# A change to a kernel

A Trainium2 kernel in Tile for eight cores. Each change is traced through the code before it is run; then its result is given, and at the end why.

## The inputs

From the reference program:

~~~python
kernel_name = 'mk_recurrent_d1_jaxref_r8_056844'
~~~

The reference program's inputs, by name, type and shape, before any split over the cores:

~~~text
L0_attn_x: bfloat16 [1, 2048, 128]
L0_attn_Wq: bfloat16 [128, 1024]
L0_attn_Wk: bfloat16 [128, 1024]
L0_attn_Wv: bfloat16 [128, 1024]
L0_attn_Wo: bfloat16 [1024, 128]
L0_attn_W_feat: bfloat16 [64, 128]
L0_ffn_Wr1: bfloat16 [128, 32]
L0_ffn_br1: bfloat16 [32]
L0_ffn_Wr2: bfloat16 [32, 8]
L0_ffn_br2: bfloat16 [8]
L0_ffn_Ws1: bfloat16 [128, 512]
L0_ffn_bs1: bfloat16 [512]
L0_ffn_Ws2: bfloat16 [512, 128]
L0_ffn_bs2: bfloat16 [128]
L0_ffn_We1: bfloat16 [8, 128, 512]
L0_ffn_be1: bfloat16 [8, 512]
L0_ffn_We2: bfloat16 [8, 512, 128]
L0_ffn_be2: bfloat16 [8, 128]
~~~

## The kernel

This version passes the check below.

~~~python
import ml_dtypes
import numpy as np
import concourse.bass as bass
import concourse.tile as tile
from concourse import mybir
F32 = mybir.dt.float32
BF16 = mybir.dt.bfloat16
ACT = mybir.ActivationFunctionType
ALU = mybir.AluOpType
AX = mybir.AxisListType
C8 = ("core_a", "core_b", "hbm")
def input_shard_spec():
    return {
        "L0_attn_x": (None, C8, None),
        "L0_attn_Wq": (None, C8),
        "L0_attn_Wk": (None, C8),
        "L0_attn_Wv": (None, C8),
    }
SCHEDULE = """
R0.b0 K0.b2 K1.b1 R0c.V K0c.V Q2.b0 K0s.V Q2c.V K1c.A Q0.b2 V0.b1 Q0c.V BR.G V0c.V A0 K1s.G Q0s.V B0
LX.A K3.b0 V1.b2 A0x.A Q2s.G B0x.A P0.G R1.b1 A1 A1x.A K3c.V R1c.V H0 Q1.b0 H0e.A R2.b1 V1c.V C0
R2c.V K3s.G Q1c.V Ra.V Rb.V C0x.A B1 Q3.b2 B1x.A Q1s.V K2.b0 P2.G Q3c.V H1 S01.b1 S01m.V C1 Rx.A
H1e.A C1x.A C2 K2c.V Q3s.G Rc.V H2 S00.b1 H2e.V C2x.A V2.b0 H3 Rd.V S10.b2 S00m.V S10m.V B3 C3 H3e.A
Re.V H4 P1.G V3.b1 V2c.V S11.b2 Y00.b0 H4e.V Rf.V B3x.A V3c.V K2s.G H5 A2 C3x.A Y00d.V S11m.V H5e.A
Y00r.V Ry.A Rg.V B2 A2x.A Y00u.V Rh.V H6 Y01.b1 H6e.V S31.b0 Ri.V Y01d.V P4.G Rj.V A3 B2x.A Y01r.V
S31m.V Y01u.V H7 P3.G H7e.V S30.b2 Y10.b0 P7.G R3.b1 A3x.A S30m.V H8 R3c.V F7 Y11.b2 Y10d.V H8e.V
Y11d.V LS.A Y10r.V G8.b1 H9 Y11r.V F3 H9e.A H10 F7x.A Y10u.V Y11u.V G8a.V T0.b0 H10e.V F3x.A P5.G
S20.b2 T0c.V T1.b1 H11 F0 H11e.V Y30.b0 F0x.A H12 S20m.V F2 Y20.b2 Y30d.V P6.G Y30r.V H12e.V Y30u.V
T1c.A H13 Y20d.V H13e.V F2x.A F4 H14 Y20r.V Y20u.V S21.b0 H14e.A S21m.V G0.b1 F4x.A G0a.V G2.b2
G2a.V Y21.b0 Y21d.V Y21r.V F5 Y31.b1 F6 Y31d.V Y21u.V Y31r.V G7.b2 F5x.A F6x.A Y31u.V T2.b0 T3.b1 F1
G7a.V T3c.V G3.b2 G6.b1 T2c.A G3a.V G6a.V XX G5.b0 G4.b2 F1x.A G5a.V G1.b1 G4a.V G1a.V W0.b0 W1.b2
g0.A m0.V g1.A m1.V a0.V END.V
"""
class InOrder:
    def __init__(self, tc, eng):
        self.tc, self.eng = tc, eng
    def __getattr__(self, name):
        fn = getattr(self.eng, name)
        def call(*args, **kwargs):
            return self.tc.keep_in_program_order(fn(*args, **kwargs))
        return call
def kernel(tc, ins, outs):
    nc = tc.nc
    pe, act_e, dve, pool = (InOrder(tc, e) for e in (nc.tensor, nc.scalar, nc.vector, nc.gpsimd))
    out = outs[0]
    x_in = ins["L0_attn_x"]
    groups = [list(range(8))]
    HD, NF, P, D = 64, 128, 128, 128
    V1 = HD + 1
    NC = 16
    zrow = nc.inline_tensor(np.zeros((1, 9, 512), ml_dtypes.bfloat16), name="zero_row")
    with tc.sbuf_pool(name="const", bufs=1) as cp, \
         tc.sbuf_pool(name="work", bufs=1) as wp, \
         tc.psum_pool(name="psum", bufs=1) as pp:
        def big(name="big"):
            return pp.tile([P, 2, 512], F32, name=name, tag="big", bufs=2)
        def small(shape, dt=F32, tag="b0"):
            return pp.tile(shape, dt, name=tag, tag=tag, bufs=1)
        xt = cp.tile([P, 2, D], BF16, name="xt")
        xs = [cp.tile([P, D], BF16, name=f"xs{t}") for t in range(2)]
        wq = cp.tile([P, P], BF16, name="wq")
        wk = cp.tile([P, P], BF16, name="wk")
        wv = cp.tile([P, P], BF16, name="wv")
        wf = cp.tile([P, NF], BF16, name="wf")
        w1 = cp.tile([P, 9, 512], BF16, name="w1")
        wl = cp.tile([P, 9, 512], BF16, name="wl")
        w1f = cp.tile([P, 9, 512], BF16, name="w1f")
        w2 = cp.tile([P, 9, 4, D], BF16, name="w2")
        wr1 = cp.tile([P, 32], BF16, name="wr1")
        br1b = cp.tile([32, 1], BF16, name="br1b")
        wr2b = cp.tile([33, 8], BF16, name="wr2b")
        b2 = cp.tile([9, D], BF16, name="b2")
        wo = cp.tile([P, 8, D], BF16, name="wo")
        We1 = ins["L0_ffn_We1"].rearrange("e c i -> c e i")
        We2 = ins["L0_ffn_We2"].rearrange("e (p j) c -> p e j c", j=4)
        def bcast(ap2d):
            return ap2d.broadcast_to([P] + list(ap2d.shape[1:]))
        Ws1 = ins["L0_ffn_Ws1"].rearrange("c (o i) -> c o i", o=1)
        def load_w1(eng, lo, hi):
            src = Ws1 if lo == 8 else We1[:, lo:hi, :]
            eng.dma_start(out=w1[1:P, lo:hi, :], in_=src[1:P])
            eng.dma_start(out=wl[1:P, lo:hi, :], in_=src[0:1].broadcast_to([P - 1, hi - lo, 512]))
        nc.sync.dma_start(out=xs[0][:], in_=x_in[0, 0:P, :])
        nc.scalar.dma_start(out=xs[1][:], in_=x_in[0, P:2 * P, :])
        load_w1(nc.sync, 8, 9)
        nc.sync.dma_start(out=w1[0:1, 8, :], in_=ins["L0_ffn_bs1"].rearrange("(o i) -> o i", o=1))
        nc.sync.dma_start(out=wk[:], in_=ins["L0_attn_Wk"][:, :])
        nc.sync.dma_start(out=wf[:], in_=ins["L0_attn_W_feat"].rearrange("(o p) f -> o p f", o=1).broadcast_to([2, 64, NF]))
        nc.sync.dma_start(out=wq[:], in_=ins["L0_attn_Wq"][:, :])
        nc.sync.dma_start(out=wv[:], in_=ins["L0_attn_Wv"][:, :])
        nc.sync.dma_start(out=wr1[:], in_=ins["L0_ffn_Wr1"][:, :])
        nc.sync.dma_start(out=br1b[:], in_=ins["L0_ffn_br1"].rearrange("(p o) -> p o", o=1))
        nc.sync.dma_start(out=wr2b[0:32, :], in_=ins["L0_ffn_Wr2"][:, :])
        nc.sync.dma_start(out=wr2b[32:33, :], in_=ins["L0_ffn_br2"].rearrange("(o e) -> o e", o=1))
        nc.sync.dma_start(out=wl[0:1, 0:8, :], in_=zrow[:, 0:8, :])
        nc.sync.dma_start(out=w1[0:1, 0:8, :], in_=ins["L0_ffn_be1"].rearrange("(o e) i -> o e i", o=1))
        load_w1(nc.sync, 0, 1)
        nc.sync.dma_start(out=b2[0:8, :], in_=ins["L0_ffn_be2"][:, :])
        nc.sync.dma_start(out=b2[8:9, :], in_=ins["L0_ffn_bs2"].rearrange("(o c) -> o c", o=1))
        nc.sync.dma_start(out=w2[:, 8], in_=ins["L0_ffn_Ws2"].rearrange("(p j) c -> p j c", j=4))
        for lo, hi in ((1, 3), (3, 5), (5, 8)):
            load_w1(nc.sync, lo, hi)
        nc.sync.dma_start(out=w2[:, 0:4], in_=We2[:, 0:4])
        nc.sync.dma_start(out=w2[:, 4:8], in_=We2[:, 4:8])
        nc.sync.dma_start(out=xt[:], in_=x_in[0].rearrange("(p t) d -> p t d", t=2))
        nc.sync.dma_start(out=wo[:], in_=ins["L0_attn_Wo"].rearrange("(b p) c -> p b c", p=P))
        zz = cp.tile([P, 512], BF16, name="zz")
        dve.memset(zz[:], 0.0)
        warm = big()
        def keep_warm(n, cols=256):
            for i in range(n):
                pe.matmul(warm[:, i % 2, 0:cols], zz[:, 0:P], zz[:, 0:cols], start=True, stop=True)
        keep_warm(6, 512)
        r1 = wp.tile([33, 256], F32, name="r1")
        wt = wp.tile([P, 2, 9], F32, name="wt")
        wtT = wp.tile([9, 256], BF16, name="wtT")
        epst = cp.tile([P, 1], F32, name="epst")
        dve.memset(epst[:], 1e-5)
        neg = cp.tile([P, NF], BF16, name="neg")
        dve.memset(neg[:], -0.5)
        dve.memset(r1[32:33, :], 1.0)
        dve.memset(wt[:, :, 8:9], 1.0)
        wsc = cp.tile([P, 1], F32, name="wsc")
        act_e.activation(wsc[:], epst[:], ACT.Sqrt)
        row = cp.tile([P, 2], F32, name="row")
        dve.memset(row[:, 0:1], 1.0)
        dve.memset(row[0:1, 0:1], 0.0)
        dve.memset(row[:, 1:2], 0.0)
        dve.memset(row[0:1, 1:2], 1.0)
        ones = cp.tile([P, P], F32, name="ones")
        pool.memset(ones[:], 1.0)
        ident = cp.tile([P, P], BF16, name="ident")
        pool.affine_select(out=ident[:], in_=ones[:], compare_op=ALU.is_equal, fill=0.0,
                                base=0, pattern=[[-1, P]], channel_multiplier=1)
        ident_f = cp.tile([P, P], F32, name="ident_f")
        pool.affine_select(out=ident_f[:], in_=ones[:], compare_op=ALU.is_equal, fill=0.0,
                                base=0, pattern=[[-1, P]], channel_multiplier=1)
        cm = cp.tile([P, 4, P], F32, name="cm")
        for i in range(4):
            pool.affine_select(out=cm[:, i, :], in_=ones[:], compare_op=ALU.is_ge, fill=0.0,
                                    base=0, pattern=[[1, P]], channel_multiplier=-1)
        vaug = wp.tile([P, NC, 2, V1], BF16, name="vaug")
        pool.memset(vaug[:, :, :, HD:V1], 1.0 / NF)
        def fold(e, eng):
            eng.tensor_tensor(out=w1f[:, e, :], in0=w1[:, e, :], in1=wl[:, e, :], op=ALU.subtract)
        pool.memset(wl[0:1, 8, :], 0.0)
        xnT = wp.tile([P, 256], BF16, name="xnT")
        xnF = wp.tile([P, 256], BF16, name="xnF")
        xlT = wp.tile([P, 256], BF16, name="xlT")
        xl = wp.tile([P, 2, D], BF16, name="xl")
        lns = []
        for t in range(2):
            xh = wp.tile([P, D], BF16, name=f"xh{t}")
            st = wp.tile([P, 6], F32, name=f"st{t}")
            mv = wp.tile([P, 2], F32, name=f"mv{t}")
            rs = wp.tile([P, 1], F32, name=f"rs{t}")
            lns.append((xh, st, mv, rs))
        for t, (xh, st, mv, rs) in enumerate(lns):
            dve.bn_stats(out=st[:], in_=xs[t][:])
            dve.bn_aggr(out=mv[:], in_=st[:])
            act_e.activation(rs[:], mv[:, 1:2], ACT.Sqrt, bias=epst[:])
        keep_warm(2)
        for t, (xh, st, mv, rs) in enumerate(lns):
            dve.reciprocal(rs[:], rs[:])
            dve.tensor_scalar(out=xh[:], in0=xs[t][:], scalar1=mv[:, 0:1], scalar2=rs[:], op0=ALU.subtract, op1=ALU.mult)
            tp = small([P, P], BF16, tag=f"b{t}")
            pe.transpose(tp[:], xh[:], ident[:])
            act_e.copy(xnT[:, t * P:(t + 1) * P], tp[:])
            keep_warm(1 + 2 * t)
        def low_part(t):
            xh, st, mv, rs = lns[t]
            xn = wp.tile([P, D], F32, name=f"xn{t}")
            dve.tensor_scalar(out=xn[:], in0=xs[t][:], scalar1=mv[:, 0:1], scalar2=rs[:], op0=ALU.subtract, op1=ALU.mult)
            dve.tensor_tensor(out=xl[:, t, :], in0=xn[:], in1=xh[:], op=ALU.subtract)
        fold(8, dve)
        low_part(0)
        dve.tensor_scalar(out=xnF[:], in0=xnT[:], scalar1=row[:, 0:1], scalar2=row[:, 1:2], op0=ALU.mult, op1=ALU.add)
        low_part(1)
        XA = [wp.tile([P, 8, P], BF16, name=f"XA{u}") for u in range(2)]
        with tc.collective(replica_groups=groups, shared_outs=[x[:] for x in XA], sems=2) as cc:
            incs = [cc.remote_dma_broadcast_einops(XA[u][:], xnT[:, u * P:(u + 1) * P], remote_sem=cc.sems[u], repeat="R p f -> S p R f") for u in range(2)]
            for u in range(2):
                cc.wait_inc(cc.sems[u], incs[u], acquire=[XA[u][:]])
        br1f = cp.tile([32, 1], F32, name="br1f")
        wr2f = cp.tile([33, 8], F32, name="wr2f")
        facc = wp.tile([P, 2, D], F32, name="facc")
        acts = {}
        tiles = {}
        def ffn1(e):
            ps = tiles["F", e] = big()
            psv = ps[:].rearrange("p a (b n) -> p (a b) n", b=2)
            for j in range(4):
                pe.matmul(psv[:, j, :], w1f[:, e, :].rearrange("p (m j) -> p j m", j=4)[:, j, :], xnF[:], start=True, stop=True)
        def ffn1_act(e):
            ps = tiles.pop(("F", e))
            act = acts[e] = wp.tile([P, 4, 256], BF16, name=f"act{e}")
            act_e.activation(act[:], ps[:].rearrange("p a (b n) -> p (a b) n", b=2), ACT.Silu)
        def ffn2(e, bank):
            act = acts[e]
            po = tiles["G", e] = small([P, 2, D], tag=bank)
            for t in range(2):
                if e == 8:
                    pe.matmul(po[:, t, :], wtT[:, t * P:(t + 1) * P], b2[:], start=True, stop=False)
                for j in range(4):
                    pe.matmul(po[:, t, :], act[:, j, t::2], w2[:, e, j, :], start=(e != 8 and j == 0), stop=(j == 3))
        def ffn2_acc(e):
            po = tiles.pop(("G", e))
            if e == 8:
                dve.tensor_copy(facc[:], po[:])
                return
            for t in range(2):
                dve.scalar_tensor_tensor(out=facc[:, t, :], in0=po[:, t, :], scalar=wt[:, t, e:e + 1], in1=facc[:, t, :], op0=ALU.mult, op1=ALU.add)
        ffn1(8)
        ffn1_act(8)
        def rt(nm, n=8):
            return wp.tile([P, 2, n], F32, name=nm)
        L, m8, dd, ex, pg, ge, us = (rt(n) for n in ("L", "m8", "dd", "ex", "pg", "ge", "us"))
        sm, ss = rt("sm", 1), rt("ss", 1)
        b8 = [P, 2, 8]
        def router(step, bank):
            def pst(shape, dt=F32):
                tiles["R"] = small(shape, dt, tag=bank)
                return tiles["R"]
            if step == "0":
                ps = pst([P, 2, P], BF16)
                for t in range(2):
                    pe.transpose(ps[:, t, :], xl[:, t, :], ident[:])
            elif step == "0c":
                dve.tensor_copy(xlT[:].rearrange("c (t p) -> c t p", t=2), tiles["R"][:])
            elif step == "1":
                ps = pst([32, 256])
                pe.matmul(ps[:], wr1[:], xnT[:], start=True, stop=False)
                pe.matmul(ps[:], wr1[:], xlT[:], start=False, stop=True)
            elif step == "1c":
                dve.tensor_scalar(out=r1[0:32, :], in0=tiles["R"][:], scalar1=br1f[:], scalar2=0.0, op0=ALU.add, op1=ALU.max)
            elif step == "2":
                lg = pst([P, 2, 8])
                for t in range(2):
                    pe.matmul(lg[:, t, :], r1[:, t::2], wr2f[:], start=True, stop=True)
            elif step == "2c":
                dve.tensor_copy(L[:], tiles["R"][:])
            elif step == "a":
                for t in range(2):
                    dve.max(out=m8[:, t, :], in_=L[:, t, :])
            elif step == "b":
                dve.tensor_tensor(out=dd[:], in0=L[:], in1=m8[:, :, 0:1].broadcast_to(b8), op=ALU.subtract)
                dve.tensor_tensor(out=ge[:], in0=L[:], in1=m8[:, :, 1:2].broadcast_to(b8), op=ALU.is_ge)
            elif step == "x":
                act_e.activation(ex[:], dd[:], ACT.Exp)
            elif step == "c":
                dve.reduce_sum(sm[:], ex[:], axis=AX.X)
            elif step == "d":
                dve.reciprocal(sm[:], sm[:])
            elif step == "e":
                dve.tensor_tensor(out=pg[:], in0=ex[:], in1=sm[:].broadcast_to(b8), op=ALU.mult)
            elif step == "f":
                dve.tensor_tensor(out=pg[:], in0=pg[:], in1=sm[:].broadcast_to(b8), op=ALU.subtract)
            elif step == "y":
                act_e.activation(us[:], pg[:], ACT.Exp, scale=0.5)
            elif step == "g":
                dve.tensor_tensor(out=us[:], in0=us[:], in1=ge[:], op=ALU.mult)
            elif step == "h":
                dve.reduce_sum(ss[:], us[:], axis=AX.X)
            elif step == "i":
                dve.reciprocal(ss[:], ss[:])
            elif step == "j":
                dve.tensor_tensor(out=wt[:, :, 0:8], in0=us[:], in1=ss[:].broadcast_to(b8), op=ALU.mult)
            elif step == "3":
                ps = pst([9, 256])
                for t in range(2):
                    pe.transpose(ps[:, t * P:(t + 1) * P], wt[:, t, :], ident_f[:])
            elif step == "3c":
                dve.tensor_copy(wtT[:], tiles["R"][:])
        def tokens(g):
            return XA[g % 2][:].rearrange("c r s -> c (r s)")[:, (g // 2) * 512:(g // 2 + 1) * 512]
        def chunk(g, i):
            return 8 * (g // 2) + 2 * i + g % 2
        G4 = 4
        kb = wp.tile([P, G4, 512], BF16, name="kb")
        ks = wp.tile([P, G4, 512], BF16, name="ks")
        qb = wp.tile([P, G4, 512], BF16, name="qb")
        qs = wp.tile([P, G4, 512], BF16, name="qs")
        kp = wp.tile([P, G4, 2, 4, NF], BF16, name="kp")
        kpT = wp.tile([P, G4, 2, 512], BF16, name="kpT")
        qpT = wp.tile([P, G4, 2, 512], BF16, name="qpT")
        sc = wp.tile([P, NC, 2, P], BF16, name="sc")
        Pf = wp.tile([P, NC, 2, V1], BF16, name="Pf")
        yb = wp.tile([P, NC, 2, HD], BF16, name="yb")
        YT = wp.tile([P, 8, 256], BF16, name="YT")
        pS = pp.tile([P, 2, V1], F32, name="pS")
        R = [slice(0, 64), slice(64, 128)]
        dn = wp.tile([P, NC, 2, 1], F32, name="dn")
        yall = wp.tile([P, 8, 256], BF16, name="yall")
        gs = wp.tile([P, 2, D], F32, name="gs")
        res = [wp.tile([P, D], BF16, name=f"res{t}") for t in range(2)]
        pr = wp.tile([P, 2, D], F32, name="pr")
        engines = {"A": act_e, "V": dve, "G": pool}
        def copy(eng, dst, src, scale=None):
            if eng == "A":
                act_e.copy(dst, src) if scale is None else act_e.mul(dst, src, scale)
            elif scale is None:
                engines[eng].tensor_copy(dst, src)
            else:
                engines[eng].tensor_scalar(out=dst, in0=src, scalar1=scale, scalar2=None, op0=ALU.mult)
        def proj(kind, G, what, arg):
            w, b, s = {"K": (wk, kb, ks), "Q": (wq, qb, qs)}[kind]
            if what == "":
                ps = tiles[kind, G] = small([P, 512], tag=arg)
                pe.matmul(ps[:], w[:], tokens(G), start=True, stop=True)
            elif what == "c":
                copy(arg, b[:, G, :], tiles.pop((kind, G))[:])
            else:
                if arg == "A":
                    act_e.activation(s[:, G, :], b[:, G, :], ACT.Square)
                else:
                    engines[arg].tensor_tensor(out=s[:, G, :], in0=b[:, G, :], in1=b[:, G, :], op=ALU.mult)
        def vproj(G, what, arg):
            if what == "":
                ps = tiles["V", G] = small([P, 4, P], tag=arg)
                for i in range(4):
                    pe.matmul(ps[:, i, :], tokens(G)[:, i * P:(i + 1) * P], wv[:], start=True, stop=True)
            else:
                ps = tiles.pop(("V", G))
                copy(arg, vaug[:, 4 * G:4 * G + 4, :, 0:HD], ps[:].rearrange("p i (a e) -> p i a e", a=2), 1.0 / NF)
        def feat_k(G, what):
            if what == "":
                ps = tiles["A", G] = big()
                psv = ps[:].rearrange("p a (i f) -> p a i f", i=4)
                for i in range(4):
                    tk = slice(i * P, (i + 1) * P)
                    for a in range(2):
                        pe.matmul(psv[:, a, i, :], kb[R[a], G, tk], wf[R[a], :], start=True, stop=False)
                    for a in range(2):
                        pe.matmul(psv[:, a, i, :], ks[R[a], G, tk], neg[R[a], :], start=False, stop=True)
            else:
                act_e.activation(kp[:, G], tiles.pop(("A", G))[:].rearrange("p a (i f) -> p a i f", i=4), ACT.Exp)
        def feat_T(kind, G, what):
            b, s, f = {"B": (kb, ks, kpT), "C": (qb, qs, qpT)}[kind]
            if what == "":
                ps = tiles[kind, G] = big()
                for a in range(2):
                    pe.matmul(ps[:, a, :], wf[R[a], :], b[R[a], G, :], start=True, stop=False)
                for a in range(2):
                    pe.matmul(ps[:, a, :], neg[R[a], :], s[R[a], G, :], start=False, stop=True)
            else:
                act_e.activation(f[:, G], tiles.pop((kind, G))[:], ACT.Exp)
        def scores(G, h, what, arg):
            if what == "":
                ps = tiles["S", G, h] = small([P, 2, 2, P], tag=arg)
                for i in range(2):
                    tk = slice((2 * h + i) * P, (2 * h + i + 1) * P)
                    for a in range(2):
                        pe.matmul(ps[:, i, a, :], kpT[:, G, a, tk], qpT[:, G, a, tk], start=True, stop=True)
            else:
                c = 4 * G + 2 * h
                ps = tiles.pop(("S", G, h))
                dve.tensor_tensor(out=sc[:, c:c + 2], in0=ps[:], in1=cm[:].rearrange("p (i a) k -> p i a k", i=2), op=ALU.mult)
        def chain(c, what, arg):
            if what == "":
                g, i = 2 * (c // 8) + c % 2, c % 8 // 2
                for a in range(2):
                    pe.matmul(pS[:, a, :], kp[:, g, a, i, :], vaug[:, 4 * g + i, a, :], start=(c == 0 and a == 0), stop=True, skip_group_check=True)
            else:
                copy(arg, Pf[:, c + 1], pS[:])
        def yout(G, h, what, arg):
            c0 = 4 * G + 2 * h
            d = dn[:, c0:c0 + 2]
            if what == "":
                ps = tiles["Y", G, h] = small([P, 2, 2, V1], tag=arg)
                for i in range(2):
                    c, q = chunk(G, 2 * h + i), c0 + i
                    tk = slice((2 * h + i) * P, (2 * h + i + 1) * P)
                    for a in range(2):
                        pe.matmul(ps[:, i, a, :], sc[:, q, a, :], vaug[:, q, a, :], start=True, stop=(c == 0))
                        if c > 0:
                            pe.matmul(ps[:, i, a, :], qpT[:, G, a, tk], Pf[:, c, a, :], start=False, stop=True)
            elif what == "d":
                dve.tensor_scalar(out=d, in0=tiles["Y", G, h][:, :, :, HD:V1], scalar1=1e-6, scalar2=None, op0=ALU.add)
            elif what == "r":
                dve.reciprocal(d, d)
            else:
                ps = tiles.pop(("Y", G, h))
                dve.tensor_tensor(out=yb[:, c0:c0 + 2], in0=ps[:, :, :, 0:HD], in1=d.broadcast_to([P, 2, 2, HD]), op=ALU.mult)
        def ytr(G, what, arg):
            if what == "":
                ps = tiles["T", G] = small([P, 4, P], BF16, tag=arg)
                for i in range(4):
                    pe.transpose(ps[:, i, :], yb[:, 4 * G + i].rearrange("p a e -> p (a e)"), ident[:])
            else:
                v, u = G // 2, G % 2
                copy(arg, YT[:, 4 * v:4 * v + 4, u * P:(u + 1) * P], tiles.pop(("T", G))[:])
        def exchange():
            with tc.collective(replica_groups=groups, shared_outs=[yall[:]], sems=1) as cc:
                (recv,) = cc.sems
                inc = cc.remote_dma_broadcast_einops(yall[:], YT[:], remote_sem=recv, rearrange="R P S F -> S P R F")
                cc.wait_inc(recv, inc, acquire=[yall[:]])
        def wout(t, bank):
            pw = tiles["W", t] = small([P, D], tag=bank)
            for hp in range(8):
                pe.matmul(pw[:], yall[:, hp, t::2], wo[:, hp, :], start=(hp == 0), stop=(hp == 7))
        def finish(step, t):
            if step == "g":
                act_e.activation(gs[:, t, :], facc[:, t, :], ACT.Silu)
            elif step == "m":
                dve.tensor_tensor(out=pr[:, t, :], in0=tiles["W", t][:], in1=gs[:, t, :], op=ALU.mult)
            else:
                dve.tensor_tensor(out=res[t][:], in0=pr[:, t, :], in1=xt[:, t, :], op=ALU.add)
        for token in SCHEDULE.split():
            name, _, arg = token.partition(".")
            k, rest = name[0], name[1:]
            if name == "XX":
                exchange()
            elif k == "W":
                wout(int(rest), arg)
            elif k in "gma" and rest in ("0", "1"):
                finish(k, int(rest))
            elif k == "L":
                act_e.activation(wsc[:], epst[:], ACT.Exp if rest == "X" else ACT.Silu)
            elif name == "END":
                finish("a", 1)
            elif name == "BR":
                pool.tensor_copy(br1f[:], br1b[:])
                pool.tensor_copy(wr2f[:], wr2b[:])
            elif k in "KQ":
                proj(k, int(rest[0]), rest[1:], arg)
            elif k == "V":
                vproj(int(rest[0]), rest[1:], arg)
            elif k == "A":
                feat_k(int(rest[0]), rest[1:])
            elif k in "BC":
                feat_T(k, int(rest[0]), rest[1:])
            elif k == "S":
                scores(int(rest[0]), int(rest[1]), rest[2:], arg)
            elif k == "H":
                chain(int(rest.rstrip("e")), "e" if rest.endswith("e") else "", arg)
            elif k == "Y":
                yout(int(rest[0]), int(rest[1]), rest[2:], arg)
            elif k == "T":
                ytr(int(rest[0]), rest[1:], arg)
            elif k == "R":
                router(rest, arg)
            elif k == "P":
                fold(int(rest), pool)
            elif k == "F":
                ffn1_act(int(rest[0])) if rest.endswith("x") else ffn1(int(rest))
            elif k == "G":
                ffn2_acc(int(rest[0])) if rest.endswith("a") else ffn2(int(rest), arg)
        every = wp.tile([P, 8, 2, D], BF16, name="every")
        with tc.collective(replica_groups=groups, shared_outs=[every[:]], sems=1) as cc:
            (recv,) = cc.sems
            inc = 0
            for t in range(2):
                inc += cc.remote_dma_broadcast_einops(every[:, :, t, :], res[t][:], remote_sem=recv, repeat="R p f -> S p R f")
            cc.wait_inc(recv, inc, acquire=[every[:]])
        nc.sync.dma_start(out=out[0].rearrange("(r p t) d -> p r t d", r=8, t=2), in_=every[:])
~~~

## The check

Each version is built for the chip and then run in the instruction-level simulator with its race detector on. The run must end, and the outputs must be finite and agree with the reference within bounds. A version can fail by a data race, a semaphore race, a deadlock, NaN or inf, wrong values, a read of memory that it has not written, or a refusal by the build. The simulator fills memory that was never written with NaN and refuses most reads of bytes that still belong to an earlier tile. Tile gives a tile its slot at its first write; tiles of one tag take their slots in the order in which the code first writes them, while other ready work may be reordered; a deadlock over slots is found when the kernel is built.

## Change 1, to the kernel above

~~~diff
--- before.py
+++ after.py
@@ -17,11 +17,11 @@
         "L0_attn_Wv": (None, C8),
     }
 SCHEDULE = """
-R0.b0 K0.b2 K1.b1 R0c.V K0c.V Q2.b0 K0s.V Q2c.V K1c.A Q0.b2 V0.b1 Q0c.V BR.G V0c.V A0 K1s.G Q0s.V B0
+R0.b0 K0.b2 K1.b1 R0c.V K0c.V Q2.b0 K0s.V Q2c.V K1c.A Q0.b2 V0.b1 Q0c.V BR.G V0c.V A0 K1s.A Q0s.V B0
 LX.A K3.b0 V1.b2 A0x.A Q2s.G B0x.A P0.G R1.b1 A1 A1x.A K3c.V R1c.V H0 Q1.b0 H0e.A R2.b1 V1c.V C0
 R2c.V K3s.G Q1c.V Ra.V Rb.V C0x.A B1 Q3.b2 B1x.A Q1s.V K2.b0 P2.G Q3c.V H1 S01.b1 S01m.V C1 Rx.A
 H1e.A C1x.A C2 K2c.V Q3s.G Rc.V H2 S00.b1 H2e.V C2x.A V2.b0 H3 Rd.V S10.b2 S00m.V S10m.V B3 C3 H3e.A
-Re.V H4 P1.G V3.b1 V2c.V S11.b2 Y00.b0 H4e.V Rf.V B3x.A V3c.V K2s.G H5 A2 C3x.A Y00d.V S11m.V H5e.A
+Re.V H4 P1.G V3.b1 V2c.G S11.b2 Y00.b0 H4e.V Rf.V B3x.A V3c.V K2s.G H5 A2 C3x.A Y00d.V S11m.V H5e.A
 Y00r.V Ry.A Rg.V B2 A2x.A Y00u.V Rh.V H6 Y01.b1 H6e.V S31.b0 Ri.V Y01d.V P4.G Rj.V A3 B2x.A Y01r.V
 S31m.V Y01u.V H7 P3.G H7e.V S30.b2 Y10.b0 P7.G R3.b1 A3x.A S30m.V H8 R3c.V F7 Y11.b2 Y10d.V H8e.V
 Y11d.V LS.A Y10r.V G8.b1 H9 Y11r.V F3 H9e.A H10 F7x.A Y10u.V Y11u.V G8a.V T0.b0 H10e.V F3x.A P5.G
~~~

### Trace

1. Two hunks, both inside `SCHEDULE`.
   - Hunk 1: `K1s.G` becomes `K1s.A`. It touches `ks[:, 1, :]` (written) and `kb[:, 1, :]` (read), both SBUF bf16 [128, 512]; the engine moves from gpsimd to scalar.
   - Hunk 2: `V2c.V` becomes `V2c.G`. It touches the tile `tiles["V", 2]` allocated by `V2.b0` (PSUM, tag b0, [128, 4, 128] fp32, 2 KiB per partition) and `vaug[:, 8:12, :, 0:64]` (SBUF bf16); the engine moves from vector to gpsimd.

2. Hunk 1, dispatch. Token `K1s.A` gives name `K1s`, arg `A`, k `K`, rest `1s`. The earlier tests do not take it: `k in "gma"` is false for `K`, and `k == "L"` is false. It reaches `proj("K", 1, "s", "A")`. `what` is neither empty nor `c`, so the else branch runs: `if arg == "A": act_e.activation(s[:, G, :], b[:, G, :], ACT.Square)`. Square is listed among ScalarE's functions in the Trainium skill, and both operands are SBUF, so the form is legal.

3. Hunk 1, does the value or the order change? Square of a bf16 value computed in fp32 and stored as bf16 is the same product as `kb*kb`. The only writer of `kb[:, 1, :]` is `K1c.A`, which precedes the token and sits on the same engine; Tile tracks the read-after-write on `kb` and supplies the semaphore. The readers of `ks[:, 1, :]` are `A1` and `B1`, both written later in the schedule, so each waits for the new writer.

4. Hunk 1, could in-order queues lock? On scalar the order around it is `K1c.A`, `K1s.A`, `LX.A`, `A0x.A`. `K1s.A` waits only for `K1c.A`, which needs matmul `K1.b1`. On PE, `A0` and `B0` precede the A0x wait and need `big` slots; `ffn1_act(8)` was issued earlier on scalar. Nothing that `K1s.A` needs lies behind it. A table load for Square would have no effect on the value: a load is placed before every activation that needs one. This hunk is sound.

5. Hunk 2, dispatch. Token `V2c.G` gives k `V`, rest `2c`, arg `G`, so `vproj(2, "c", "G")` runs. It does `ps = tiles.pop(("V", G))` and then `copy(arg, vaug[:, 4 * G:4 * G + 4, :, 0:HD], ps[:].rearrange("p i (a e) -> p i a e", a=2), 1.0 / NF)`.

6. In `copy`, eng is `G`, scale is 1/128. The first test `eng == "A"` is false, `scale is None` is false, so the last branch runs: `engines[eng].tensor_scalar(out=dst, in0=src, scalar1=scale, scalar2=None, op0=ALU.mult)`, with `engines["G"]` equal to `pool`, that is `InOrder(tc, nc.gpsimd)`.

7. Where does `src` live? `V2.b0` ran `ps = tiles["V", G] = small([P, 4, P], tag=arg)`, and `small` is `pp.tile(...)` with `tc.psum_pool(name="psum", bufs=1) as pp`. So the gpsimd instruction's `in0` is a PSUM operand. Is any redirection possible? `InOrder.__getattr__` only fetches the named method of the given engine and calls `keep_in_program_order`; the engine is explicit, not `nc.any`, so Tile's routing away from GpSimd does not apply.

8. The hardware rule. The Trainium skill's PSUM page states that GpSimd can neither read nor write PSUM, and that a GpSimd op with a PSUM operand fails the back end's verifier ("GPSIMD Instructions cannot access PSUM"). The operand is therefore illegal on this engine whatever the timing.

9. Do the other `.G` tokens put PSUM on gpsimd? `K1s.G` (old), `Q2s.G`, `K3s.G`, `Q3s.G`, `K2s.G` multiply `kb`/`qb`, SBUF. `P*.G` calls `fold` on `w1`, `wl`, `w1f`, SBUF. `BR.G` copies `br1b`, `wr2b`, SBUF. Every PSUM evacuation elsewhere carries `.V` or `.A`. `V2c.G` is the sole PSUM access on gpsimd.

10. Would dependencies fail otherwise? The b0 slot released by `V2c` is next used by `Y00.b0`, two tokens on; `vaug[:, 8:12]` is first read by `H4`'s neighbours: c=8 maps to g=2, i=0, after `V2c` in the text. The ordering would hold by tracking, so no race or deadlock comes ahead of the operand fault.

11. Weighing: hunk 1 is an ordinary legal move. Hunk 2 issues a gpsimd `tensor_scalar` reading PSUM, certain on every schedule and met when the instruction is built or verified, before anything runs. The forecast is a refusal by the build.

Verdict before the run: the build refuses it (chance of passing: 2 in 100).

### Result

The version was refused by the build.

~~~text
ValueError: I-463 (InstTensorScalarPtr): ins[0], tensor 'b0_428', is in PSUM, which the Pool engine (nc.gpsimd) cannot read or write, and the compiler refuses it. Issue this instruction on nc.vector or nc.scalar, or give it a tensor in SBUF
~~~

## Trying a fix

Steps 5 to 8 found this fault: `ins[0]` of I-463 is the `in0=src` of `V2c.G`, and `b0_428` is the PSUM tile that `V2.b0` took. The repair needs an engine that reads PSUM; `V2c.A` supplies one and keeps the copy off vector.

~~~diff
--- before.py
+++ after.py
@@ -22,5 +22,5 @@
 R2c.V K3s.G Q1c.V Ra.V Rb.V C0x.A B1 Q3.b2 B1x.A Q1s.V K2.b0 P2.G Q3c.V H1 S01.b1 S01m.V C1 Rx.A
 H1e.A C1x.A C2 K2c.V Q3s.G Rc.V H2 S00.b1 H2e.V C2x.A V2.b0 H3 Rd.V S10.b2 S00m.V S10m.V B3 C3 H3e.A
-Re.V H4 P1.G V3.b1 V2c.G S11.b2 Y00.b0 H4e.V Rf.V B3x.A V3c.V K2s.G H5 A2 C3x.A Y00d.V S11m.V H5e.A
+Re.V H4 P1.G V3.b1 V2c.A S11.b2 Y00.b0 H4e.V Rf.V B3x.A V3c.V K2s.G H5 A2 C3x.A Y00d.V S11m.V H5e.A
 Y00r.V Ry.A Rg.V B2 A2x.A Y00u.V Rh.V H6 Y01.b1 H6e.V S31.b0 Ri.V Y01d.V P4.G Rj.V A3 B2x.A Y01r.V
 S31m.V Y01u.V H7 P3.G H7e.V S30.b2 Y10.b0 P7.G R3.b1 A3x.A S30m.V H8 R3c.V F7 Y11.b2 Y10d.V H8e.V
~~~

`V2c.A` runs `act_e.mul` with the constant 1/128, from PSUM to bf16 SBUF. Scalar takes it after `H3e.A` and before `B3x.A`; it needs only `V2.b0`, issued earlier, so no queue closes a cycle. `Y00.b0` and `H8` wait for it by tracking. Scaling by a power of two keeps the values. No PSUM operand is left on gpsimd. The new risk is the scalar `mul` branch, which no earlier token used. Chance of passing: 93 in 100.

The patched version passed the check.

The run confirms that the refusal is gone and that both moves, `K1s.A` and `V2c.A`, build and pass together; neither was run alone, and the patched version was not run on a chip. The patch cures the fault: the PSUM read now stands on an engine that may make it. It adds no ordering rule and keeps both moves off their old engines, giving up only gpsimd as the place for `V2c`. The printed schedule shows no other place to mend.

## Why change 1 failed

The rule that decides the case is that gpsimd can neither read nor write PSUM. It comes from the message, and the Trainium skill's PSUM page agrees. No wait or other schedule order would make the operand legal.

Before the change `V2c.V` put the same copy on vector, which may read PSUM; the letter in the schedule was all that protected it.

On a chip. The build refuses this version, so no program exists and nothing reaches a chip.

The trace in hindsight. The forecast before the first run was right, for the right cause. Steps 6 to 8 decided it.

Step 10 is false in "first read by `H4`'s neighbours". `chain(4)` gives g = 0, i = 2 and reads `vaug[:, 2]`. The first reader of `vaug[:, 8:12]` is `H8`: g = 2, i = 0, index 8. It comes later in the schedule, so the conclusion about order stands.

The refusal alone did not test the move of `K1s` to scalar. The patched version keeps `K1s.A` and passed, which agrees with steps 2 to 4, though only together with `V2c.A`.

To carry over. When a schedule letter moves a copy to another engine, follow each of its operands back to the pool that allocated it: vector and scalar can read and write PSUM, but gpsimd can do neither.
